# A change to a kernel

A Trainium2 kernel in raw Bass for eight cores. Each change is traced through the code before it is run; then its result is given, and at the end why.

## The inputs

From the reference program:

~~~python
kernel_name = 'mk_sandwich_d2_jaxref_1024_98ed29'
~~~

The reference program's inputs, by name, type and shape, before any split over the cores:

~~~text
L0_attn_x: float32 [16, 2048, 1024]
L0_attn_wq: float32 [1024, 256]
L0_attn_bq: float32 [256]
L0_attn_wqc: float32 [256, 896]
L0_attn_bqc: float32 [896]
L0_attn_wqr: float32 [1024, 128]
L0_attn_bqr: float32 [128]
L0_attn_wkv: float32 [1024, 256]
L0_attn_bkv: float32 [256]
L0_attn_wkr: float32 [1024, 128]
L0_attn_bkr: float32 [128]
L0_attn_wkc: float32 [256, 896]
L0_attn_bkc: float32 [896]
L0_attn_wv: float32 [256, 1024]
L0_attn_bv: float32 [1024]
L0_attn_wo: float32 [1024, 1024]
L0_attn_bo: float32 [1024]
L0_ffn_W_fc: float32 [4096, 1024]
L0_ffn_ln_w: float32 [4096]
L0_ffn_ln_b: float32 [4096]
L0_ffn_W_proj: float32 [1024, 4096]
L1_attn_w_qkv: float32 [1024, 3072]
L1_attn_w_out: float32 [1024, 1024]
L1_attn_b_out: float32 [1024]
L1_attn_mask_logits: float32 [33]
L1_ffn_q_node_w: float32 [15, 1024]
L1_ffn_q_node_b: float32 [15]
L1_ffn_q_w1: float32 [16, 1024, 64]
L1_ffn_q_b1: float32 [16, 64]
L1_ffn_q_w2: float32 [16, 64, 1024]
L1_ffn_q_b2: float32 [16, 1024]
L1_ffn_k_node_w: float32 [15, 1024]
L1_ffn_k_node_b: float32 [15]
L1_ffn_k_w1: float32 [16, 1024, 64]
L1_ffn_k_b1: float32 [16, 64]
L1_ffn_k_w2: float32 [16, 64, 1024]
L1_ffn_k_b2: float32 [16, 1024]
L1_ffn_v_node_w: float32 [15, 1024]
L1_ffn_v_node_b: float32 [15]
L1_ffn_v_w1: float32 [16, 1024, 64]
L1_ffn_v_b1: float32 [16, 64]
L1_ffn_v_w2: float32 [16, 64, 1024]
L1_ffn_v_b2: float32 [16, 1024]
~~~

## The kernel

This version passes the check below. Parts that the changes do not touch are left out, as marked.

~~~python
import math
import numpy as np
from contextlib import ExitStack
import concourse.bass as bass
import concourse.mybir as mybir
from concourse.bass_utils import run_bass_kernel_spmd
F32 = mybir.dt.float32
BF16 = mybir.dt.bfloat16
AF = mybir.ActivationFunctionType
ALU = mybir.AluOpType
AX = mybir.AxisListType
P = 128
S = 2048
D = 1024
NT = 16
NQB = 4
# ... lines 17 to 20 left out
NSCR = 6
# ... lines 22 to 24 left out
STG_KB, PT_KB, QZ_KB, POST_KB = 145, 153, 159, 179
TRI_KB, E16_KB, ONEROW_KB, MX_KB = 191, 191.25, 191.53125, 191.78125
EC_KB, SUM_KB, REC_KB, ROW_KB, G_KB, NW_KB = 192, 194, 196, 197, 199, 203
ONES_KB = 205.5
ARENA_KB = 206
class Queue:
# ... lines 31 to 34 left out
        self.items = []
        self.seen = {}
    def put(self, fn, after=(), signal=True, landing=None):
        most = {}
        for sem, val in flat(after):
            if val > most.get(sem.name, (sem, 0))[1]:
                most[sem.name] = (sem, val)
        waits = []
        for name, tok in most.items():
            if self.seen.get(name, 0) < tok[1]:
                self.seen[name] = tok[1]
                waits.append(tok)
        if landing is not None:
            self.items.append((fn, waits, (landing.sem, 16)))
            landing.count += 16
            return (landing.sem, landing.count)
        if signal:
            self.count += 1
            self.items.append((fn, waits, (self.sem, 1)))
            return (self.sem, self.count)
        self.items.append((fn, waits, None))
        return None
    def run(self, e):
        for fn, waits, inc in self.items:
            last = None
            if waits and self.attach and fn is not None:
                last = waits[-1]
# ... lines 62 to 67 left out
            if last is not None:
                ins.wait_op(last[0], last[1], "sem-ge")
# ... lines 70 to 85 left out
        self.idx = idx
        self.free = []
        self.ready = 0.0
class Side:
    def __init__(self):
        self.gens = []
    def add(self, gen):
        self.gens.append(gen)
    def step(self, n=1):
        for _ in range(n):
            for _ in range(len(self.gens)):
# ... lines 97 to 102 left out
                if waits is not True:
                    break
class Ctx:
    def __init__(self, nc, stack):
# ... lines 107 to 112 left out
        self.gp = Queue(sem("gp"), True)
        self.sp = Queue(sem("sp"), True)
        self.nland = 0
        self.arena = stack.enter_context(
            nc.sbuf_tensor("arena", [P, int(ARENA_KB * 512)], BF16))
        self.cols = stack.enter_context(nc.sbuf_tensor("cols", [P, 448], F32))
# ... lines 119 to 121 left out
        self.bank = [Bank(i) for i in range(8)]
        self.side = Side()
# ... lines 124 to 127 left out
    def landing(self):
        self.nland += 1
        return Landing(self.stack.enter_context(self.nc.semaphore(f"dma{self.nland}")))
    def bf(self, kb, n, p0=0, p1=P):
        o = int(round(kb * 512))
        return self.arena[p0:p1, o:o + n]
    def f32(self, kb, n, p0=0, p1=P):
        o = int(round(kb * 512))
        return self.arena[p0:p1, o:o + 2 * n].bitcast(F32)
    def col(self, n):
        o = self.ncol
        self.ncol += n
        assert self.ncol <= 448
        return self.cols[:, o:o + n]
# ... lines 142 to 145 left out
    def ps(self, b, n=1):
        return self.pall[:, b * 512:(b + n) * 512]
    def psbf(self, b):
        return self.pall[:, b * 512:(b + 1) * 512].bitcast(BF16)
    def mm(self, out, lhsT, rhs, start, stop, after=(), signal=False):
        return self.pe.put(lambda e: e.matmul(out, lhsT, rhs, start=start, stop=stop),
                           after, signal)
    def tr(self, out, in_, ident, after=(), signal=False):
        def f(e):
            with self.nc.allow_low_precision(reason="bf16 transpose"):
                return e.transpose(out, in_, ident)
        return self.pe.put(f, after, signal)
    def activ(self, out, in_, func, bias=0.0, scale=1.0, after=()):
        return self.act.put(
            lambda e: e.activation(out, in_, func, bias=bias, scale=scale), after)
    def tt(self, q, out, a, b, op, after=()):
        return q.put(lambda e: e.tensor_tensor(out, a, b, op), after)
# ... lines 163 to 168 left out
    def stt(self, q, out, a, s, b, op0, op1, after=()):
        return q.put(lambda e: e.scalar_tensor_tensor(out, a, s, b, op0, op1), after)
    def copy(self, q, out, in_, after=()):
        return q.put(lambda e: e.tensor_copy(out, in_), after)
    def red(self, out, in_, op, after=(), absval=None):
# ... lines 174 to 176 left out
    def memset(self, q, ap, v, after=()):
        return q.put(lambda e: e.memset(ap, v), after)
    def dmat(self, out, in_, landing, after=()):
        return self.sp.put(lambda e: e.dma_start_transpose(out, in_), after,
                           landing=landing)
    def dma(self, out, in_, landing, after=(), q=None):
        return (q or self.sp).put(lambda e: e.dma_start(out=out, in_=in_), after,
                                  landing=landing)
# ... lines 185 to 188 left out
    def idle(self):
        self.tick(0.3, 1, 0 if self.side.gens else 1)
# ... lines 191 to 193 left out
    def pause(self, us):
        until = self.now + us
        while self.now < until:
            yield True
# ... lines 198 to 223 left out
def v3(ap, a, b):
    return ap.rearrange("p (a b) -> p a b", a=a)
# ... lines 226 to 362 left out
def emit_consts(k):
    d = k.d
    k.tri = k.bf(TRI_KB, 128)
# ... lines 366 to 369 left out
    k.rec = k.bf(REC_KB, 512)
# ... lines 371 to 373 left out
    k.i16 = k.col(16)
    k.epsneg = k.col(1)
    k.half = k.col(1)
    z = k.memset(k.gp, k.onerow, 0.0)
    t = [k.memset(k.gp, k.ones, 1.0), k.memset(k.gp, k.epsneg, -0.5),
         k.memset(k.gp, k.half, 0.5), k.memset(k.gp, k.rec, 0.0),
         k.memset(k.gp, k.brow, 0.0),
         k.memset(k.gp, k.onerow[0:1, :], 1.0, [z])]
    k.t_ones = t[-1]
    k.bias = {}
    for n in ("l0_bq", "l0_bkv", "l0_bqc", "l0_bkc", "l0_bqr", "l0_bkr",
              "l1f_q_b1", "l1f_k_b1", "l1f_v_b1", "l0f_lnw"):
        k.bias[n] = k.col(INPUTS[n][1])
    k.nb = k.col(1)[0:80, :]
    k.cnegs = [[k.col(1) for _ in range(NT)] for _ in range(NSEQ)]
    k.scr = [dict(st=k.col(12), ag=k.col(2), ve=k.col(1), rs=k.col(1)) for _ in range(NSCR)]
    k.nscr = 0
    k.xr = [k.f32(POST_KB + 4 * i, 1024) for i in range(2)]
    k.xrl = [k.landing() for _ in range(2)]
    k.xst = [k.landing() for _ in range(2)]
    k.xrfree = [[], []]
    k.xnb = [k.bf(POST_KB + 8 + 2 * i, 1024) for i in range(2)]
    k.xnbfree = [[], []]
    k.xnbl = [k.landing() for _ in range(2)]
    k.ntile = 0
    k.ntilex = 0
    k.XT = v3(k.bf(XT_KB, 8 * S), 8, S)
    k.K = v3(k.bf(K_KB, 8 * S), 8, S)
    k.Q = v3(k.bf(Q_KB, 8 * S), 8, S)
    k.V = k.bf(V_KB, 16 * 1040)
    k.WO = v3(k.bf(WO_KB, 8 * 1024), 8, 1024)
    k.zt = [None] * NT
    k.xrbusy = [False, False]
# ... lines 407 to 415 stand in the diff
    k.t_tri = [k.dma(k.tri, d["c_tri"], k.landing(), q=k.gp),
               k.dma(k.e16, d["c_e16"], k.landing(), q=k.gp)]
    k.t_mx = k.dma(k.mx, d["c_mx"], k.landing(), q=k.gp)
def land(k, name):
    if name not in k.l:
        k.l[name] = k.landing()
    return k.l[name]
def tile_rows(t):
    return slice(t * P, (t + 1) * P)
def load_resid(k, src, t, after):
    i = k.ntile % 2
    k.ntile += 1
    while k.xrbusy[i]:
        yield True
    k.xrbusy[i] = True
    tok = k.dma(k.xr[i], src[tile_rows(t), :], k.xrl[i], [after, k.xrfree[i]])
    return i, tok
def emit_stats(k, halves, after, scale=None):
    s = k.scr[k.nscr % NSCR]
    k.nscr += 1
    a = k.dve.put(lambda e: e.bn_stats(s["st"][:, 0:6], halves[0]), after)
    b = k.dve.put(lambda e: e.bn_stats(s["st"][:, 6:12], halves[1]), ())
    c = k.dve.put(lambda e: e.bn_aggr(s["ag"], s["st"]), [a, b])
    if scale is None:
        e_ = k.ts(k.dve, s["ve"], s["ag"][:, 1:2], EPS, None, ALU.add, after=c)
    else:
        f = k.ts(k.dve, s["ve"], s["ag"][:, 1:2], scale, scale, ALU.mult, ALU.mult,
                 after=c)
        e_ = k.ts(k.dve, s["ve"], s["ve"], EPS, None, ALU.add, after=f)
    r = k.tt(k.gp, s["rs"], s["ve"], k.epsneg, ALU.pow, after=[e_, k.t_ones])
    return s, c, r
def emit_norm_tile(k, src, src_tok, t, xt_free, xout, lo=None):
    s, c, r = emit_stats(k, (src[:, 0:512], src[:, 512:1024]), src_tok)
    yield from k.pause(3.0)
# ... lines 450 to 452 left out
    a = k.ts(k.dve, xnb, src, s["ag"][:, 0:1], s["rs"], ALU.subtract, ALU.mult,
             after=[c, r, k.xnbfree[j]])
    done = [a]
    if lo is not None:
        done.append(lo["emit"](src, s, xnb, a))
    yield
    w = k.dmat(k.XT[:, :, tile_rows(t)], xnb, k.xnbl[j], [a, xt_free])
    k.xnbfree[j] = [w]
    if lo is not None:
        lo["tr"](t)
    xout[t] = w
    return done
def emit_post(k, ps, ps_tok, banks_give, t, xi, x_tok, seq, xt_free, xout, lo=None):
    s, c, r = emit_stats(k, (ps[:, 0:512], ps[:, 512:1024]), ps_tok)
    yield from k.pause(3.0)
    z = k.xr[xi]
    cn = k.cnegs[seq][t]
    a = k.stt(k.dve, z, ps, s["rs"], z, ALU.mult, ALU.add, after=[r, x_tok])
    banks_give(a)
    m = k.stt(k.dve, cn, s["ag"][:, 0:1], s["rs"], cn, ALU.mult, ALU.add, after=[c, r])
    st = k.dma(k.d["z"][seq][tile_rows(t), :], z, k.xst[xi], [a])
    k.zt[t] = st
    yield
    done = yield from emit_norm_tile(k, z, a, t, xt_free, xout, lo)
    k.xrfree[xi] = [st] + done
    k.xrbusy[xi] = False
# ... lines 479 to 485 stand in the diff
    sl = [[land(k, f"sum{i}{j}") for j in range(2)] for i in range(2)]
    steps = []
    for qb in range(NQB):
        for c in range(8):
            nk = 4 * qb + 4 if causal else 16
            for kt in range(nk):
                off = max(0, kt - 4 * qb) * 128 if causal else 0
                steps.append((qb, c, kt, off, kt == nk - 1))
    sbank = [(k.bank[0], k.bank[1]), (k.bank[2], k.bank[3])]
    k.ob = [k.bank[4], k.bank[5]]
    pt_free = k.zone.setdefault("pt", [[], [], []])
    stg_free = k.zone.setdefault("stg", [[], []])
    sum_toks = []
    state = {"npair": 0, "sum_toks": [], "evac": [], "late": None}
    k.zone.setdefault("sum", [])
    k.zone.setdefault("rec", [])
    k.zone["rec_used"] = False
    p_tok = {}
    def emit_s(i):
        qb, c, kt, off, last = steps[i]
        s = sbank[i % 2]
        n = 512 - off
        for h in range(2):
            lhs = k.K[64 * h:64 * h + 64, c, kt * 128:(kt + 1) * 128]
            rhs = k.Q[64 * h:64 * h + 64, c, qb * 512 + off:(qb + 1) * 512]
            out = k.ps(s[h].idx)[:, off:512]
            tok = k.mm(out, lhs, rhs, True, True,
                       [s[h].free, q_tok(qb), k_tok] if True else (), h == 1)
        k.last_qk = tok
        j = i % 3
        src = v3(k.ps(s[0].idx, 2), 2, 512)[:, :, off:512]
        dst = pt[j][:, :, off:512]
        e = k.activ(dst, src, AF.Exp, bias=bias_of(qb, c), scale=0.125,
# ... lines 519 to 529 stand in the diff
        vb = kt * 1040 + c * 130
        for h in range(2):
            ob = k.ob[h]
            tok = k.mm(k.ps(ob.idx)[:, off:512],
                       k.V[:, vb + 2 * h:vb + 2 * h + 128], pt[j][:, h, off:512],
                       kt == 0, last,
                       [p_tok[i], v_tok] + ([ob.free] if kt == 0 else []), h == 1)
        pt_free[j] = [tok]
        if not last:
# ... lines 539 to 545 stand in the diff
        swap_banks()
        qs = slice(qb * 512, (qb + 1) * 512)
        a = k.copy(k.gp, k.Q[0:64, c, qs], stg[par][0:64, 0:512], [w0])
        b = k.copy(k.dve, k.Q[64:128, c, qs], stg[par][64:128, 512:1024], [w1])
        s0 = k.dma(sums[2 * c:2 * c + 1, :], stg[par][64:65, 0:512], sl[par][0],
                   [w0, k.zone["sum"]])
        s1 = k.dma(sums[2 * c + 1:2 * c + 2, :], stg[par][63:64, 512:1024], sl[par][1],
                   [w1])
        stg_free[par] = [a, b, s0, s1]
# ... lines 555 to 561 stand in the diff
        ready = [b for b in k.xpool if b.ready <= k.now]
        if len(ready) < 2 or k.want:
            return
        for b in k.ob:
# ... lines 566 to 594 stand in the diff
        emit_recip()
    k.zone["vfree"] = [pt_free[j][0] for j in range(3)]
def emit_finish_qb(k, qb, r, evac, w_tok, load_src, load_after, seq, xt_free, xout,
# ... lines 598 to 604 stand in the diff
                   [r, b.free, k.t_ec, k.t_ones], True)
        yield
        o = k.tt(k.dve, k.Q[:, c, qs], k.Q[:, c, qs], k.ps(b.idx), ALU.mult,
                 [tok, evac])
        k.give([b], o, 1.6)
        oks.append(o)
    k.zone["rec"] = [tok]
    k.zone["rec_used"] = False
    yield from k.pause(1.0)
    live = []
    def tile_gen(t):
        xi, x_tok = yield from load_resid(k, load_src, t, load_after(t))
        banks = yield from k.take(2)
        ps = k.ps(banks[0].idx, 2)
        ts_ = tile_rows(t)
        n = 0
        for half in range(2):
            for c in range(9):
                hs = slice(half * 512, (half + 1) * 512)
                if c == 0:
                    tok = k.mm(ps[:, hs], k.onerow, k.brow[:, hs], True, False,
                               [b_.free for b_ in banks] + [w_tok, k.t_ones])
                else:
                    tok = k.mm(ps[:, hs], k.Q[:, c - 1, ts_], k.WO[:, c - 1, hs], False,
# ... lines 629 to 634 left out
        yield from emit_post(k, ps, tok, lambda a: k.give(banks, a, 2.2), t, xi, x_tok,
                             seq, xt_free, xout, lo)
        live.remove(t)
    for t in range(4 * qb, 4 * qb + 4):
        while len(live) > 1:
            yield True
        live.append(t)
        k.side.add(tile_gen(t))
        yield
    while live:
        yield True
    if after_tiles is not None:
        yield from after_tiles(qb)
A_KB = [dict(wq=32, wkv=36, wqr=40, wkr=44, cos=145, sin=149, wqc=153, wv=175),
        dict(wq=165, wkv=169, wqr=145, wkr=149, cos=153, sin=157, wqc=161, wv=175)]
def a_state(k, wstart):
    k.astate = {"w": {}, "xin": [None] * NT, "wstart": wstart}
def emit_a_weights(k, seq):
    d = k.d
    st = k.astate
    def wload(name, kb, kc, n, after=()):
        v = v3(k.bf(kb, kc * n), kc, n)
        tok = k.dma(v, d[name].rearrange("(c p) m -> p c m", p=P), land(k, name),
                    [st["wstart"], after], q=k.gp)
# ... lines 659 to 668 stand in the diff
                      q=k.gp)
# ... lines 670 to 679 stand in the diff
    st = k.astate
    st["start"] = start
    x = d["x_in"][seq]
# ... lines 683 to 701 stand in the diff
        src = xs[i]
        s, c, r = emit_stats(k, (src[:, 0:512], src[:, 512:1024]), x_tok[t])
        yield from k.pause(2.5)
        n = k.stt(k.dve, nmr[:, i:i + 1], s["ag"][:, 0:1], -1.0, s["rs"], ALU.mult,
                  ALU.mult, [c, r])
        a = k.activ(xb[i], src, AF.Identity, bias=nmr[:, i:i + 1], scale=s["rs"],
                    after=[n, bfree[i]])
        xfree[i] = [a]
# ... lines 710 to 717 stand in the diff
        while len(live) > 2:
            yield True
        live.append(t)
        k.side.add(tile(t))
        yield
def emit_block_a(k, seq, xout):
    d = k.d
    zone = k.zone
    if seq == 0:
        a_state(k, [])
        head = emit_a_start(k, 0, [])
        next(head)
# ... lines 730 to 736 stand in the diff
    start = [st_["start"], zone.get("end", [])]
    x = d["x_in"][seq]
    w = st_["w"]
    wload = st_["wload"]
    xin = st_["xin"]
    cosb, sinb = st_["cosb"], st_["sinb"]
    ct, st = st_["cos"], st_["sin"]
    wload("l0_wv", A_KB[seq]["wv"], 2, 1024, start)
# ... lines 745 to 751 stand in the diff
        for kc in range(nk):
            tok = k.mm(k.ps(b.idx), lhs(kc), rhs(kc), kc == 0, kc == nk - 1,
                       [after, b.free] if kc == 0 else (), kc == nk - 1)
        k.tick(1.76 if nk == 8 else 0.6, 2, 2)
# ... lines 756 to 766 stand in the diff
            for oc in range(2):
                b, tok = group(lambda kc: wv_[:, kc, oc * 128:(oc + 1) * 128],
                               lambda kc: k.XT[:, kc, cs], 8, [xts, wt])
                bs.append((b, tok))
# ... lines 771 to 773 left out
            a1 = k.stt(k.dve, t1, k.ps(bs[0][0].idx), k.bias[bname][:, 0:1],
                       cosb[:, cs], ALU.add, ALU.mult,
                       [bs[0][1], ct, rope_free[i], k.t_const, start])
            a2 = k.stt(k.dve, t2, k.ps(bs[1][0].idx), k.bias[bname][:, 1:2],
                       sinb[:, cs], ALU.add, ALU.mult, [bs[1][1], st])
            bs[0][0].free = [a1]
            bs[1][0].free = [a2]
            a3 = k.tt(k.dve, t1, t1, t2, ALU.add, [a1, a2])
# ... lines 782 to 788 stand in the diff
                b, tok = group(lambda kc: wv_[:, kc, oc * 128:(oc + 1) * 128],
                               lambda kc: k.XT[:, kc, cs], 8, [xts, wt])
                a = k.activ(dst[:, oc, cs], k.ps(b.idx), AF.Gelu,
                            bias=k.bias[bname][:, oc:oc + 1],
# ... lines 793 to 799 stand in the diff
    wload("l0_wkc", 145, 2, 896, [tr_done, pe_stage1])
    bvb = k.f32(149, 1024)
    bsrc = bass.AP(d["l0_bv"].tensor, d["l0_bv"].offset, [[0, P], [1, 1024]])
    t_bv = k.dma(bvb, bsrc, land(k, "bvb"), [tr_done, pe_stage1])
    state["ring"] = [k.bank[4], k.bank[5]]
    state["n"] = 0
    k.xpool = []
    bt = zone["vones"] = emit_vones(k, [start, tr_done, [tq[("l0_bkr", nq)] for nq in range(4)],
# ... lines 808 to 817 stand in the diff
                tok = k.mm(ps[:, hs], ckv[:, kc, tile_rows(t)], wvv[:, kc, hs], kc == 0,
                           kc == 1, [wvt, tq[("l0_bkv", t // 4)], s[half].free], kc == 1)
        out = dims(k.V[:, t * 1040:t * 1040 + 1], [[130, 8], [66, 2], [1, 64]])
        src = ps.rearrange("p (c h d) -> p c h d", c=8, h=2)
        a = k.tt(k.dve, out, src, bvb.rearrange("p (c h d) -> p c h d", c=8, h=2), ALU.add,
                 [tok, bt, start, t_bv])
        s[0].free = [a]
        s[1].free = [a]
        vtoks.append(a)
        k.tick(0.9, 1, 1)
        return tok
    sqb = [k.bf(POST_KB + 4 * i, S) for i in range(2)]
    sqfree = [k.xrfree[0] + k.xrfree[1], k.xrfree[0] + k.xrfree[1]]
    state["nsq"] = 0
    nmax = [k.named("a_q2", 4)[0:16, :],
            k.named("a_k2", 4)[0:16, :]]
    def norm_mms(c, dst, tok, first, last):
        i = state["nsq"] % 2
        state["nsq"] += 1
        sq = k.tt(k.dve, sqb[i], dst[:, c, :], dst[:, c, :], ALU.mult, [tok, sqfree[i]])
        def later():
            for nq in range(4):
                t_ = k.mm(k.ps(nq), k.e16[:, 14 - 2 * c:142 - 2 * c],
                          sqb[i][:, nq * 512:(nq + 1) * 512], first, last,
# ... lines 842 to 846 left out
    for idx, (wname, bname, src, dst, rb) in enumerate((
# ... lines 848 to 852 left out
        for c in range(7):
            for nq in range(NQB):
                cs = slice(nq * 512, (nq + 1) * 512)
                b, tok = group(lambda kc: wv_[:, kc, c * 128:(c + 1) * 128],
                               lambda kc: src[:, kc, cs], 2, [tq[(sb, nq)], wt])
                a = k.activ(dst[:, c, cs], k.ps(b.idx), AF.Gelu,
                            bias=k.bias[bname][:, c:c + 1],
                            after=[tok, start, pe_stage1, tr_done])
                b.free = [a]
                nc_ = 28 * idx + 4 * c + nq
                if nc_ >= 6 and nc_ % 5 == 0 and len(vtoks) < 11:
                    v_tile()
# ... lines 865 to 869 left out
        m = k.red(nmax[idx], v3(k.pall[0:16, 0:2048], 4, 512), ALU.max, [t_])
        for nq in range(4):
            k.bank[nq].free = [m]
    k2 = k.named("a_k2m", 1)[0:16, :]
    m1 = k.red(k2, nmax[1], ALU.max, [m])
    pr = k.named("a_pr", 64)
    pr16 = pr[0:16, :]
# ... lines 877 to 882 stand in the diff
    m4 = k.red(nb32, k.ps(0)[:, 0:64].rearrange("p (a b) -> p a b", b=2), ALU.max, [tok])
    k.bank[0].free = [m4]
    m5 = k.tt(k.gp, nb32, nb32, dims(k.half[:, 0:1], [[0, 32]]), ALU.pow, [m4])
    while len(vtoks) < NT:
        tok = v_tile()
        if len(vtoks) == NT - 1:
            m6 = k.ts(k.dve, nb32, nb32, -0.125, None, ALU.mult, after=[m5])
    a = vtoks[-1]
    wo_free = [tok, wdone]
    t_wo = k.dma(k.WO, d["l0_wo"].rearrange("(c p) m -> p c m", p=P), land(k, "l0_wo"),
                 [wo_free, a], q=k.gp)
    t_bo = k.dma(k.brow[0:1, :], d["l0_bo"], land(k, "brow"), [start, k.t_ones], q=k.gp)
# ... lines 895 to 897 left out
    k.xpool = [k.bank[6], k.bank[7]]
    for i in range(2):
        k.xrfree[i] = list(sqfree)
        k.xnbfree[i] = k.xnbfree[i] + list(sqfree)
    k.zone["pt"] = [[tok, wdone, tr_done] for _ in range(3)]
    k.zone["stg"] = [[tok, wdone, a, tr_done] for _ in range(2)]
    zone["v_done"] = [tok]
    def finish(qb, r, evac):
        while seq == 0 and qb == 3 and "qz_done" not in zone:
            yield True
        yield from emit_finish_qb(k, qb, r, evac, [t_wo, t_bo], x, lambda t: None,
# ... lines 909 to 915 stand in the diff
QCOL = {}
def quant_tile(k, m, i):
    if m == 0:
# ... lines 919 to 925 left out
    tok = k.dma(k.f32(QZ_KB + 4 * j, 1024), quant_tile(k, m, i), land(k, f"q{j}"), fr[j])
    return j, tok
def emit_quant_sum(k, m):
    acc = k.named(f"qacc{m}", 32)
    jobs = [quant_load(k, m, 0), quant_load(k, m, 1)]
    yield from k.pause(3.0)
    for i in range(32):
        j, tok = jobs.pop(0)
        a = k.red(acc[:, i:i + 1], k.f32(QZ_KB + 4 * j, 1024), ALU.add, [tok], absval=True)
# ... lines 935 to 937 left out
        yield from k.pause(SUM_US)
# ... lines 939 to 944 left out
    tok = k.mm(k.ps(b.idx)[:, 0:1], k.ones, acc[:, 0:1], True, True, [r, b.free, k.t_ones],
               True)
# ... lines 947 to 961 left out
def emit_quant_tiles(k):
    d = k.d
    zone = k.zone
# ... lines 965 to 986 left out
    state = {"over": False}
    zone["wfc_st"] = []
    zone["w2_st"] = []
    def sums():
# ... lines 991 to 1014 left out
        zone["uv_st"] = k.dma(d["uv"], uv, k.landing(), [uvt])
    k.bg.add(sums())
    n = 0
    for m in range(2):
        thr, tt_ = zone[f"thr{m}"]
        jobs = [quant_load(k, m, 0), quant_load(k, m, 1)]
        yield from k.pause(3.0)
        for i in range(32):
            o = n % nt
            n += 1
            while busy[o]:
# ... lines 1026 to 1028 left out
            halves = []
            for h in range(2):
                r = 2 * (n % 2) + h
                hs = slice(h * 512, (h + 1) * 512)
                a = k.ts(k.gp, t1[r], W[:, hs], thr[:, 1:2], None, ALU.is_lt,
                         after=[tok, tt_, t1free[r]])
                halves.append((r, hs, a))
            yield from k.pause(TERN_US)
            for r, hs, a in halves:
# ... lines 1038 to 1043 stand in the diff
            if m == 0:
                c, q = i // 4, i % 4
                wv = k.d["wfc"].rearrange("q p (c m) -> q p c m", c=8)
                otfree[o] = []
# ... lines 1048 to 1054 left out
    state["over"] = True
    while "uv_st" not in zone:
        yield True
    zone["qz_done"] = list(zone["qfree"]) + list(otfree) + [zone["uv_st"]]
def emit_prep_wqf(k):
    d = k.d
    zone = k.zone
    m = k.col(2)
    dead = [zone["wo"], zone["o"], zone["stg"], zone["pt"], zone["sum"]]
    tab = v3(k.f32(155, 512), 4, 128)
    lt = [k.dma(tab[0:33, 0, :], d["c_dftc"], k.landing(), dead),
# ... lines 1066 to 1072 stand in the diff
    a = k.dve.put(lambda e: e.reciprocal(m[0:33, 0:1], m[0:33, 0:1]), [a])
    a = k.tt(k.dve, m[0:33, 0:1], m[0:33, 0:1], m[0:33, 0:1], ALU.mult, [a])
    a = k.tt(k.dve, m[0:33, 0:1], m[0:33, 0:1], m[0:33, 1:2], ALU.mult, [a])
    b = k.ts(k.dve, tab[0:33, 2, :], tab[0:33, 0, :], m[0:33, 0:1], None, ALU.mult,
             after=[a, lt])
    c = k.ts(k.dve, tab[0:33, 3, :], tab[0:33, 1, :], m[0:33, 0:1], None, ALU.mult,
             after=[a])
    yield from k.pause(3.0)
# ... lines 1081 to 1083 left out
    tok = k.mm(k.ps(bk.idx)[:, 0:64], tab[0:33, 3, :], tab[0:33, 1, 0:64], False, True,
               (), True)
# ... lines 1086 to 1088 left out
    e0 = k.copy(k.dve, abd[0:64, 0:64], k.ps(bk.idx)[0:64, 0:64], [tok, z])
    e1 = k.copy(k.dve, abd[64:128, 64:128], k.ps(bk.idx)[64:128, 0:64], [tok, z])
    k.give([bk], e1, 1.5)
    yield from k.pause(1.5)
    out = k.bf(137, 1024)
    ofree = []
    wl = [land(k, "q0"), land(k, "q1")]
    Ws = [k.f32(129 + 4 * i, 1024) for i in range(2)]
    wfree = [dead, dead]
    def load(c):
# ... lines 1099 to 1104 stand in the diff
        for hh in range(2):
            (bk,) = yield from k.take()
            for q in range(4):
                dc_ = hh * 4 + q
                t_ = k.mm(k.ps(bk.idx)[:, q * 128:(q + 1) * 128],
                          W[:, dc_ * 128:(dc_ + 1) * 128], abd, True, True,
                          [toks[c], e0, e1, bk.free] if q == 0 else (), q == 3)
                yield
            e = k.copy(k.dve, out[:, hh * 512:(hh + 1) * 512], k.ps(bk.idx), [t_, ofree])
# ... lines 1114 to 1116 left out
        if c + 2 < 8:
            toks.append(load(c + 2))
# ... lines 1119 to 1123 left out
def emit_casts(k):
    k.cast = {}
    ls = [land(k, f"cast{c}") for c in range(8)]
    last = [[] for _ in ls]
# ... lines 1128 to 1134 left out
def emit_block_b(k, seq, xin, xout):
    d = k.d
    zone = k.zone
# ... lines 1138 to 1149 left out
    state = {}
# ... lines 1151 to 1171 left out
    for g in range(4):
        cs = slice(g * 512, (g + 1) * 512)
        while any(xin[t] is None for t in range(4 * g, 4 * g + 4)):
            k.idle()
        xts = [xin[t] for t in range(4 * g, 4 * g + 4)]
# ... lines 1177 to 1211 left out
        if g == 0:
            lo = k.f32(147, 1024)
            bc = []
            for nm, ap, row in (("u", ubc, 0), ("v", vbc, 1), ("l", lo, 2)):
                for h in range(2):
                    src = d["uv"][32 * h + row:32 * h + row + 1, :]
                    src = bass.AP(src.tensor, src.offset, [[0, P], [1, 512]])
                    bc.append(k.dma(ap[:, h * 512:(h + 1) * 512], src,
                                    land(k, f"bc{nm}{h}"),
                                    [zone["uv_st"], zone["wo"], zone["stg"],
                                     zone["pt"]]))
            vt = k.tt(k.dve, vbc, vbc, lo, ALU.add, bc)
            ty_free = [[vt], [vt]]
        bk = k.bank[3]
        while g > 0 and bk not in k.xpool:
# ... lines 1227 to 1234 left out
        m = k.ts(k.dve, mu4, k.ps(3)[:, 0:4], -1.0 / 4096.0, None, ALU.mult, after=[tok])
        v_ = k.ts(k.dve, v4, k.ps(3)[:, 4:8], 1.0 / 4096.0, EPS, ALU.mult, ALU.add)
        q_ = k.tt(k.dve, r4, mu4, mu4, ALU.mult, [m])
        v_ = k.tt(k.dve, v4, v4, r4, ALU.subtract, [v_, q_])
# ... lines 1239 to 1245 stand in the diff
            s = slots[tl % 2]
            ps = k.ps(s[0].idx, 2)
            xi, x_tok = k.main(load_resid(k, d["z"][seq], t, [k.zt[t]]))
            for hc in range(32):
                for half in range(2):
                    hs = slice(half * 512, (half + 1) * 512)
                    tok = k.mm(ps[:, hs], HG[:, hc, tl * 128:(tl + 1) * 128],
                               W2[:, hc, hs], hc == 0, hc == 31,
# ... lines 1254 to 1259 left out
            y1 = k.stt(k.dve, ty, ubc, mu4[:, tl:tl + 1], ps, ALU.mult, ALU.add,
# ... lines 1261 to 1263 left out
            y2 = k.stt(k.dve, ty, ty, r4[:, tl:tl + 1], vbc, ALU.mult, ALU.add, [y1, r_, vt])
            def post(t=t, ty=ty, y2=y2, xi=xi, x_tok=x_tok, xt_free=xt_free):
                def give(a_):
                    ty_free[t % 2] = [a_]
                yield from emit_post(k, ty, y2, give, t, xi, x_tok, seq, xt_free,
# ... lines 1269 to 1279 left out
def emit_block_c(k, seq, xin, xout):
    d = k.d
    zone = k.zone
# ... lines 1283 to 1296 left out
    ring = [k.bank[i] for i in (4, 5, 6, 7)]
# ... lines 1298 to 1304 left out
    for nq in range(NQB):
        cs = slice(nq * 512, (nq + 1) * 512)
        while any(xin[t] is None for t in range(4 * nq, 4 * nq + 4)):
            k.idle()
        xts = [xin[t] for t in range(4 * nq, 4 * nq + 4)]
# ... lines 1310 to 1340 left out
    k_tok = a
# ... lines 1342 to 1347 left out
    qtok = {}
# ... lines 1349 to 1353 left out
    state = {"n": 0}
    def emit_q(qb):
        cs = slice(qb * 512, (qb + 1) * 512)
        xts = [xin[t] for t in range(4 * qb, 4 * qb + 4)]
# ... lines 1358 to 1366 left out
        toks = []
# ... lines 1368 to 1413 left out
        qtok[qb] = toks
# ... lines 1415 to 1423 left out
    for t in range(NT):
        s = slots[t % 3]
        ps = k.ps(s[0].idx, 2)
        for half in range(2):
            hs = slice(half * 512, (half + 1) * 512)
# ... lines 1429 to 1440 left out
    t_wo = k.dma(k.WO, wide("l1_wo"), land(k, "c_wo"), wv_done, q=k.gp)
    if seq == 0:
        k.bg.add(emit_casts(k))
    k.xpool = [k.bank[6], k.bank[7]]
    k.bank[6].free = list(k.bank[6].free)
    xn32 = k.f32(QZ_KB + 6, 1024)
    lob = k.bf(QZ_KB + 10, 1024)
    XLT = v3(k.bf(QZ_KB + 12, 4096), 8, 512)
    G = k.bf(G_KB, S, 0, 80)
    fr = {"xn32": [wk_done], "lob": [wk_done], "xlt": [wk_done]}
    lot = {}
    def lo_emit(src, s, xnb, a):
        f = k.ts(k.dve, xn32, src, s["ag"][:, 0:1], s["rs"], ALU.subtract, ALU.mult,
                 after=[fr["xn32"]])
        g = k.tt(k.dve, lob, xn32, xnb, ALU.subtract, [f, a, fr["lob"]])
# ... lines 1456 to 1458 left out
    def lo_tr(t):
        w = k.dmat(XLT[:, :, (t % 4) * 128:(t % 4 + 1) * 128], lob, land(k, "lot"),
                   [lot["tok"], fr["xlt"]])
        fr["lob"] = [w]
# ... lines 1463 to 1468 stand in the diff
            [lot[t] for t in range(4 * qb, 4 * qb + 4)]
        n = 0
        for wgt, src in ((nwh, None), (nwl, None), (nwh, XLT)):
            for dc in range(8):
                rhs = k.XT[:, dc, cs] if src is None else XLT[:, dc, :]
                tok = k.mm(ps, wgt[:, dc, :], rhs, n == 0, n == 23,
# ... lines 1475 to 1481 left out
        g = k.ts(k.dve, G[:, cs], ps, k.nb, 0.0, ALU.add, ALU.is_ge, after=[tok])
# ... lines 1483 to 1485 left out
    lo = {"emit": lo_emit, "tr": lo_tr}
    zone["g_tok"] = [None] * NQB
    zone["sel"] = [None] * NQB
    def finish(qb, r, evac):
        return emit_finish_qb(k, qb, r, evac, [t_wo, t_bo], d["z"][seq],
# ... lines 1491 to 1494 left out
    def qtokens(qb):
        while qb not in qtok:
            k.idle()
        return qtok[qb]
    def btokens(qb):
        while qb not in btok:
            k.idle()
        return btok[qb]
    k.side.add(emit_q(1))
    def q_then_finish(qb, r, evac):
        if qb + 2 < NQB:
# ... lines 1506 to 1508 left out
        yield from finish(qb, r, evac)
# ... lines 1510 to 1518 left out
                k.give([b], zone["sel"][g], 1.4)
        if qb == 1:
            zone["vw1"] = k.dma(k.Q[:, :, 0:1024], d["h_l1f_v_w1"], land(k, "d_v1"),
# ... lines 1522 to 1528 stand in the diff
    d = k.d
    zone = k.zone
    W = {}
    def wload(f, i, a1, after):
        t1 = k.dma(a1, d[f"h_l1f_{f}_w{i}"], land(k, f"d_{f}{i}"),
                   [k.cast[f"l1f_{f}_w{i}"], after])
        W[(f, i)] = (a1, t1)
    W[("v", 1)] = (k.Q[:, :, 0:1024], zone["vw1"])
    late = [zone["vfree"], zone["stg"], zone["pt"], zone["sum"], zone["q_done"]]
    wload("v", 2, v3(k.bf(48, 8192), 8, 1024), [k.last_qk])
# ... lines 1539 to 1541 left out
    def b2load(f, kb, after):
        ap = k.bf(kb, 1024, 0, MXC)
        b2[f] = (ap, k.dma(ap, d[f"l1f_{f}_b2"], land(k, f"b2{f}"), after, q=k.gp))
    b2load("v", SUM_KB, late)
    G = k.bf(G_KB, S, 0, 80)
    HM = [v3(k.bf(STG_KB + 8 * i, 4096), 8, 512) for i in range(2)]
    hm_free = [[late], [zone["vfree"], zone["pt"], zone["q_done"]]]
    SEL = [k.bf(kb, 512, 0, MXC) for kb in SEL_KB]
    sel = zone["sel"]
    sel_st = [None] * 4
    MS = [v3(k.bf(kb, 4096), 8, 512) for kb in (QZ_KB + 12, POST_KB)]
# ... lines 1553 to 1556 left out
    acc_free = []
    accb_free = []
# ... lines 1559 to 1570 left out
    st = {"nh": 0, "no": 0, "ns": 1, "nsq": 0, "alt": 0}
# ... lines 1572 to 1592 left out
    def hidden(f, g):
# ... lines 1594 to 1596 left out
        cs = slice(g * 512, (g + 1) * 512)
        while gt[g] is None or any(xin[t] is None for t in range(4 * g, 4 * g + 4)):
            k.idle()
        xts = [xin[t] for t in range(4 * g, 4 * g + 4)]
# ... lines 1601 to 1612 left out
        toks = [sel[g]]
# ... lines 1614 to 1645 left out
    def out_fm(f, g, hd, dst, after, mx_dst, then):
        i, toks, _ = hd
        H = HM[i]
        cs = slice(g * 512, (g + 1) * 512)
# ... lines 1650 to 1652 left out
        for ds in range(8):
# ... lines 1654 to 1692 left out
    def out_v(g, hd):
        i, toks, _ = hd
# ... lines 1695 to 1698 left out
        for tl in range(4):
# ... lines 1700 to 1703 left out
            for half in range(2):
                hs = slice(half * 512, (half + 1) * 512)
# ... lines 1706 to 1734 left out
    for n in range(12):
# ... lines 1736 to 1754 left out
        elif f == "q":
            qtok = out_fm("q", g, hd, k.XT, [hd[2]], q2[:, g:g + 1],
# ... lines 1757 to 1769 left out
    rec = [k.named("b_mu", 4), k.named("b_r", 4)]
    def scores(qb):
        i = qb % 2
        cs = slice(qb * 512, (qb + 1) * 512)
        acc = None
        toks = []
        for kt in range(16):
            b = sring[sstate["n"] % 4]
            sstate["n"] += 1
            for dc in range(8):
                tok = k.mm(k.ps(b.idx), k.K[:, dc, kt * 128:(kt + 1) * 128],
                           k.XT[:, dc, cs], dc == 0, dc == 7,
                           [outtok["k"], outtok["q"], b.free] if dc == 0 else (), dc == 7)
            e = k.activ(Pm[i][:, kt, :], k.ps(b.idx), AF.Exp, bias=nb4[:, qb:qb + 1],
                        scale=1.0 / 32.0, after=[tok, btok[qb], pfree[i]])
            b.free = [e]
            toks.append(e)
            if kt == 0:
                acc = k.copy(k.dve, PS[i], Pm[i][:, kt, :], [e, psfree[i]])
            else:
                acc = k.tt(k.dve, PS[i], PS[i], Pm[i][:, kt, :], ALU.add, [e, acc])
            k.tick(2.1, 1)
            if norms:
                norms.pop(0)()
        ptok[qb] = (toks, acc)
        return tok
    def values(qb):
        i = qb % 2
        toks, acc = ptok[qb]
# ... lines 1799 to 1806 left out
        b.free = [r]
        for tl in range(4):
# ... lines 1809 to 1811 left out
            xi, x_tok = k.main(load_resid(k, d["z"][seq], t, [k.zt[t]]))
            for kt in range(16):
                for half in range(2):
                    hs = slice(half * 512, (half + 1) * 512)
# ... lines 1816 to 1821 left out
            def post(t=t, ps=ps, s=s, tok=tok, xi=xi, x_tok=x_tok, rc=rec[i][:, tl:tl + 1],
# ... lines 1823 to 1825 left out
                yield from k.pause(3.0)
                z = k.xr[xi]
                cn = k.cnegs[seq][t]
                a1 = k.tt(k.dve, sc["rs"], sc["rs"], rc, ALU.mult, [rr])
                a2 = k.stt(k.dve, z, ps, sc["rs"], z, ALU.mult, ALU.add, [a1, x_tok])
                s[0].free = [a2]
                s[1].free = [a2]
                a3 = k.stt(k.dve, sc["ve"], sc["ag"][:, 0:1], sc["rs"], cn, ALU.mult,
                           ALU.add, [a1, c])
                a4 = k.ts(k.dve, z, z, sc["ve"], None, ALU.subtract, after=[a2, a3])
                o = k.dma(d["y_out"][seq][tile_rows(t), :], z, k.xst[xi], [a4])
# ... lines 1837 to 1840 left out
                yield
            g = post()
            next(g)
            k.side.add(g)
# ... lines 1845 to 1851 stand in the diff
    scores(1)
# ... lines 1853 to 1861 stand in the diff
        k.idle()
    zone["end"] = [end, zone["d_last"]]
def emit_all(k):
    emit_consts(k)
    for seq in range(NSEQ):
        xb, xc, xd = [None] * NT, [None] * NT, [None] * NT
        emit_block_a(k, seq, xb)
        emit_block_b(k, seq, xb, xc)
        emit_block_c(k, seq, xc, xd)
        emit_block_d(k, seq, xd)
    for q in (k.sp, k.gp):
        q.put(None, k.outs)
def build_program():
    nc = bass.Bass("TRN2", target_bir_lowering=False)
    with ExitStack() as stack:
# ... lines 1877 to 1880 left out
        block.gpsimd(lambda e: k.gp.run(e))
# ... lines 1882 to 1898 left out
~~~

## The check

Each version is built for the chip and then run in the instruction-level simulator with its race detector on. The run must end, and the outputs must be finite and agree with the reference within bounds. A version can fail by a data race, a semaphore race, a deadlock, NaN or inf, wrong values, a read of memory that it has not written, or a refusal by the build. The simulator fills memory that was never written with NaN and refuses most reads of bytes that still belong to an earlier tile.

## Change 1, to the kernel above

~~~diff
--- before.py
+++ after.py
@@ -407,9 +407,11 @@
     k.l = {}
     k.zone = {}
     k.want = False
+def emit_biases(k):
+    d = k.d
+    k.t_const = [k.dma(ap, d[n], k.landing()) for n, ap in k.bias.items()]
 def emit_late_consts(k):
     d = k.d
-    k.t_const = [k.dma(ap, d[n], k.landing()) for n, ap in k.bias.items()]
     k.t_const.append(k.dma(k.nb, d["l1f_nb"], k.landing()))
     k.t_i16 = k.dma(k.i16[0:16, :], d["c_ident"][0:16, 0:16], k.landing())
     k.t_ec = k.dma(k.ec, d["c_ec"], k.landing(), q=k.gp)
@@ -479,7 +481,8 @@
 def emit_vones(k, after):
     v = dims(k.V[:, 64:65], [[130, 128], [1, 2]])
     return k.memset(k.gp, v, 1.0, after)
-def emit_attention(k, tag, causal, bias_of, bias_tok, q_tok, k_tok, v_tok, finish, rate):
+def emit_attention(k, tag, causal, bias_of, bias_tok, q_tok, k_tok, v_tok, finish, rate,
+                   act_copy=False):
     pt = [v3(k.bf(PT_KB + 2 * i, 1024), 2, 512) for i in range(3)]
     stg = [k.f32(STG_KB + 4 * i, 1024) for i in range(2)]
     sums = k.f32(SUM_KB, 512, 0, 16)
@@ -519,11 +522,15 @@
                     after=[tok, bias_tok(qb), pt_free[j]])
         s[0].free = [e]
         s[1].free = [e]
+        p_tok[i] = e
+        if qb == 0:
+            emit_mask(i)
+    def emit_mask(i):
+        qb, c, kt, off, last = steps[i]
         if causal and kt >= 4 * qb:
-            dd = pt[j][:, :, off:off + 128]
+            dd = pt[i % 3][:, :, off:off + 128]
             tri = dims(k.tri, [[0, 2], [1, 128]])
-            e = k.tt(k.dve, dd, dd, tri, ALU.mult, [e, k.t_tri])
-        p_tok[i] = e
+            p_tok[i] = k.tt(k.dve, dd, dd, tri, ALU.mult, [p_tok[i], k.t_tri])
     def emit_pv(i):
         qb, c, kt, off, last = steps[i]
         j = i % 3
@@ -539,7 +546,11 @@
             return
         par = state["npair"] % 2
         state["npair"] += 1
-        w0 = k.copy(k.dve, stg[par][:, 0:512], k.ps(k.ob[0].idx), [tok, stg_free[par]])
+        if act_copy:
+            w0 = k.activ(stg[par][:, 0:512], k.ps(k.ob[0].idx), AF.Identity,
+                         after=[tok, stg_free[par]])
+        else:
+            w0 = k.copy(k.dve, stg[par][:, 0:512], k.ps(k.ob[0].idx), [tok, stg_free[par]])
         w1 = k.copy(k.dve, stg[par][:, 512:1024], k.ps(k.ob[1].idx), [tok, stg_free[par]])
         k.ob[0].free = [w0]
         k.ob[1].free = [w1]
@@ -555,7 +566,7 @@
         state["sum_toks"] += [s0, s1]
         state["evac"] += [a, b]
         if c == 7:
-            state["late"] = [3, qb, state["sum_toks"], state["evac"]]
+            state["late"] = [3, qb, state["sum_toks"], state["evac"], 0]
             state["sum_toks"] = []
             state["evac"] = []
     def swap_banks():
@@ -566,29 +577,36 @@
             b.ready = k.now + 2.0
         k.xpool, k.ob = k.ob, ready
     def emit_recip():
-        n, qb, toks, evac = state["late"]
+        n, qb, toks, evac, part = state["late"]
         if n > 0:
             state["late"][0] -= 1
             return
-        state["late"] = None
-        while k.zone["rec_used"]:
-            k.idle()
-        k.zone["rec_used"] = True
-        rec = k.rec[0:16, :]
+        if part == 0:
+            while k.zone["rec_used"]:
+                k.idle()
+            k.zone["rec_used"] = True
+        cols = slice(part * 128, (part + 1) * 128)
         def frec(e):
             with k.nc.allow_low_precision(reason="recip"):
-                return e.reciprocal(rec, sums)
+                return e.reciprocal(k.rec[0:16, cols], sums[:, cols])
         r = k.dve.put(frec, [toks, k.zone["rec"]])
+        if part < 3:
+            state["late"][4] += 1
+            return
+        state["late"] = None
         k.zone["sum"] = [r]
         k.side.add(finish(qb, r, evac))
     for i in range(len(steps)):
         emit_s(i)
+        if i >= 1 and steps[i - 1][0]:
+            emit_mask(i - 1)
         if i >= 2:
             emit_pv(i - 2)
         if state["late"]:
             emit_recip()
-        rs, rb = rate(steps[i][0], i)
+        rs, rb = rate(steps[i][0], i, causal and steps[i][2] >= 4 * steps[i][0])
         k.tick(0.55 + 0.55 * (512 - steps[i][3]) / 512, rs, rb)
+    emit_mask(len(steps) - 1)
     emit_pv(len(steps) - 2)
     emit_pv(len(steps) - 1)
     while state["late"]:
@@ -598,7 +616,7 @@
                    lo=None, after_tiles=None):
     qs = slice(qb * 512, (qb + 1) * 512)
     oks = []
-    yield from k.pause(2.0)
+    yield from k.pause(7.0 if qb == NQB - 1 else 2.0)
     for c in range(8):
         (b,) = yield from k.take()
         tok = k.mm(k.ps(b.idx), k.ec[:, c * 128:(c + 1) * 128], k.rec, True, True,
@@ -659,10 +677,13 @@
         st["w"][name] = (v, tok)
     st["wload"] = wload
     at = A_KB[seq]
+    if seq == 0:
+        k.identb = k.bf(113, 128)
+        k.t_identb = k.dma(k.identb, d["c_ident"], k.landing(), q=k.gp)
+        wload("l0_wq", at["wq"], 8, 256)
+        yield
+        wload("l0_wkv", at["wkv"], 8, 256)
     wload("l0_wqr", at["wqr"], 8, 256)
-    yield
-    if seq == 0:
-        st["wstart"] = [st["x3"]]
     st["cosb"] = k.bf(at["cos"], S)
     st["sinb"] = k.bf(at["sin"], S)
     st["cos"] = k.dma(st["cosb"], d["c_cos"], land(k, "cos"), st["wstart"],
@@ -670,10 +691,11 @@
     st["sin"] = k.dma(st["sinb"], d["c_sin"], land(k, "sin"), st["wstart"],
                       q=k.gp)
     wload("l0_wkr", at["wkr"], 8, 256)
-    wload("l0_wq", at["wq"], 8, 256)
-    wload("l0_wkv", at["wkv"], 8, 256)
     if seq == 0:
         emit_late_consts(k)
+    else:
+        wload("l0_wq", at["wq"], 8, 256)
+        wload("l0_wkv", at["wkv"], 8, 256)
     wload("l0_wqc", at["wqc"], 2, 896)
 def emit_a_start(k, seq, start):
     d = k.d
@@ -683,19 +705,19 @@
     for t in range(NT):
         k.t_cneg = k.memset(k.dve, k.cnegs[seq][t], 0.0)
     xs = [k.f32(97 + 4 * i, 1024) for i in range(4)]
-    xb = [k.bf(52 + 2 * i, 1024) for i in range(4)]
+    xb = [k.bf(kb, 1024) for kb in ((G_KB, G_KB + 2, POST_KB + 8, POST_KB + 10) if seq else
+                                    (52, 54, 56, 58))]
     xl = [land(k, f"pre{i}") for i in range(4)]
     bl = [land(k, f"preb{i}") for i in range(4)]
     nmr = k.named("a_nmr", 4)
     xfree = [[st["wstart"]] for _ in range(4)]
-    bfree = [[start] for _ in range(4)]
+    bfree = [[st["wstart"]] for _ in range(4)]
     x_tok = {}
     def load(t):
         i = t % 4
         x_tok[t] = k.dma(xs[i], x[tile_rows(t), :], xl[i], xfree[i])
     for t in range(4):
         load(t)
-    st["x3"] = x_tok[3]
     live = []
     def tile(t):
         i = t % 4
@@ -710,8 +732,22 @@
         if t + 4 < NT:
             load(t + 4)
         yield
-        w = k.dmat(k.XT[:, :, tile_rows(t)], xb[i], bl[i], [a, start])
-        bfree[i] = [w]
+        while not start and seq:
+            yield True
+        if seq == 0:
+            yield from k.pause(1.5)
+            b = k.bank[6 + t % 2]
+            for dc in range(8):
+                ds = slice(dc * 128, (dc + 1) * 128)
+                tok = k.tr(k.psbf(b.idx)[:, ds], xb[i][:, ds], k.identb,
+                           [a, k.t_identb, b.free] if dc == 0 else (), dc == 7)
+            w = k.activ(k.XT[:, :, tile_rows(t)], v3(k.psbf(b.idx), 8, 128), AF.Identity,
+                        after=[tok])
+            b.free = [w]
+            bfree[i] = [tok]
+        else:
+            w = k.dmat(k.XT[:, :, tile_rows(t)], xb[i], bl[i], [a, start])
+            bfree[i] = [w]
         st["xin"][t] = w
         live.remove(t)
     for t in range(NT):
@@ -730,7 +766,8 @@
         k.side.add(head)
         first = emit_a_weights(k, 0)
         next(first)
-        while k.astate["xin"][2] is None:
+        emit_biases(k)
+        while k.astate["xin"][3] is None:
             k.idle()
         next(first, None)
     st_ = k.astate
@@ -745,7 +782,7 @@
     k.xpool = []
     cq = v3(k.bf(129, 2 * S), 2, S)
     ckv = v3(k.bf(137, 2 * S), 2, S)
-    state = {"n": 0, "ring": list(k.bank)}
+    state = {"n": 0, "ring": k.bank[0:6] if seq == 0 else list(k.bank)}
     def group(lhs, rhs, nk, after):
         b = state["ring"][state["n"] % len(state["ring"])]
         state["n"] += 1
@@ -756,11 +793,7 @@
         return b, tok
     tq = {}
     rope_free = [[], []]
-    for nq in range(NQB):
-        while any(xin[t] is None for t in range(4 * nq, 4 * nq + 4)):
-            k.idle()
-        cs = slice(nq * 512, (nq + 1) * 512)
-        xts = [xin[t] for t in range(4 * nq, 4 * nq + 4)]
+    def rotary(nq, cs, xts):
         for name, bname, dst in (("l0_wqr", "l0_bqr", k.Q), ("l0_wkr", "l0_bkr", k.K)):
             wv_, wt = w[name]
             bs = []
@@ -782,7 +815,9 @@
             a = k.activ(dst[:, 7, cs], t1, AF.Gelu, after=[a3, start])
             rope_free[i] = [a]
             tq[(bname, nq)] = a
-            tr_done = a3
+            state["tr"] = a3
+        return tok
+    def content(nq, cs, xts):
         for name, bname, dst in (("l0_wq", "l0_bq", cq), ("l0_wkv", "l0_bkv", ckv)):
             wv_, wt = w[name]
             for oc in range(2):
@@ -793,7 +828,15 @@
                             after=[tok, k.t_const, start])
                 b.free = [a]
                 tq[(bname, nq)] = a
-                pe_stage1 = tok
+        return tok
+    for nq in range(NQB):
+        while any(xin[t] is None for t in range(4 * nq, 4 * nq + 4)):
+            k.idle()
+        cs = slice(nq * 512, (nq + 1) * 512)
+        xts = [xin[t] for t in range(4 * nq, 4 * nq + 4)]
+        for part in ((content, rotary) if seq == 0 else (rotary, content)):
+            pe_stage1 = part(nq, cs, xts)
+        tr_done = state["tr"]
         if seq == 0 and nq == 1:
             k.bg.add(emit_quant_all(k))
     k.drain()
@@ -808,10 +851,11 @@
                                         [tq[("l0_bqr", nq)] for nq in range(4)]])
     wvv, wvt = w["l0_wv"]
     vtoks = []
+    vslots = [(k.bank[6], k.bank[7])]
     def v_tile():
         t = len(vtoks)
-        s = (k.bank[6], k.bank[7])
-        ps = k.ps(6, 2)
+        s = vslots[t % len(vslots)]
+        ps = k.ps(s[0].idx, 2)
         for half in range(2):
             hs = slice(half * 512, (half + 1) * 512)
             for kc in range(2):
@@ -877,6 +921,9 @@
     m2 = k.ts(k.dve, nmax[0], nmax[0], k2, None, ALU.mult, after=[m1])
     m3 = k.tt(k.dve, v3(pr16, 4, 16), dims(nmax[0], [[1, 4], [0, 16]]),
               dims(k.i16[0:16, :], [[0, 4], [1, 16]]), ALU.mult, [m2, k.t_i16])
+    vslots.append((k.bank[4], k.bank[5]))
+    while len(vtoks) < NT - 3:
+        v_tile()
     tok = k.mm(k.ps(0)[:, 0:64], k.ones[0:16, :], pr16, True, True,
                [m3, k.t_ones, k.bank[0].free], True)
     nb32 = k.named("a_nb", 32)
@@ -909,7 +956,7 @@
                                   seq, [pe_stage1, zone.get("qz_done", [])], xout)
     emit_attention(k, "a", True, lambda qb, c: nb32[:, qb * 8 + c:qb * 8 + c + 1],
                    lambda qb: m6, lambda qb: qk[0], qk[1], a, finish,
-                   lambda qb, i: (1, 2))
+                   lambda qb, i, diag: (1, 1 if diag and qb else 3), act_copy=seq == 0)
     if seq == 0:
         while "qz_done" not in zone:
             k.tick(0.5, 1, 2)
@@ -1038,6 +1085,8 @@
                 b = k.stt(k.dve, ot[o][:, hs.start // 512, :], W[:, hs], thr[:, 0:1], t1[r], ALU.is_gt,
                           ALU.subtract, [tok, a, tt_, otfree[o]])
                 t1free[r] = [b]
+                if hs.start == 0:
+                    yield
             zone["qfree"][j] = [b]
             if i + 2 < 32:
                 jobs.append(quant_load(k, m, i + 2))
@@ -1066,7 +1115,7 @@
           k.dma(tab[0:33, 1, :], d["c_dfts"], k.landing(), dead),
           k.dma(m[0:33, 0:1], d["l1_mask"], k.landing()),
           k.dma(m[0:33, 1:2], d["c_dftk"], k.landing())]
-    yield
+    yield from k.pause(20.0)
     a = k.activ(m[0:33, 0:1], m[0:33, 0:1], AF.Exp, scale=-1.0, after=lt)
     yield
     a = k.ts(k.dve, m[0:33, 0:1], m[0:33, 0:1], 1.0, None, ALU.add, after=[a])
@@ -1099,6 +1148,7 @@
         return k.dma(Ws[c % 2], d["l1_wqT"][c * 128:(c + 1) * 128, :], wl[c % 2],
                      wfree[c % 2])
     toks = [load(0), load(1)]
+    yield from k.pause(12.0)
     for c in range(8):
         W = Ws[c % 2]
         ev = []
@@ -1239,7 +1289,7 @@
         r_ = k.tt(k.gp, r4, v4, dims(k.epsneg, [[0, 4]]), ALU.pow, [v_])
         bk.free = [m, v_]
         k.xpool = [bk]
-        if seq == 0 and g == 0:
+        if seq == 0 and g == 1:
             k.bg.add(emit_prep_wqf(k))
         for tl in range(4):
             t = 4 * g + tl
@@ -1463,6 +1513,7 @@
         lot[t] = w
     def route(qb):
         cs = slice(qb * 512, (qb + 1) * 512)
+        yield from k.pause(9.0)
         (b,) = yield from k.take()
         ps = k.ps(b.idx)[0:80, :]
         need = [xout[t] for t in range(4 * qb, 4 * qb + 4)] + \
@@ -1522,7 +1573,7 @@
                                 [zone["o"], k.cast["l1f_v_w1"]])
     emit_attention(k, "c", False,
                    lambda qb, c: nbias[qb % 2][:, c:c + 1], btokens, qtokens, k_tok, [a],
-                   q_then_finish, lambda qb, i: (2 if qb and i % 4 == 0 else 1, 1))
+                   q_then_finish, lambda qb, i, diag: (2 if qb and i % 4 == 0 else 1, 1))
     while k.bg.gens:
         k.tick(0.3, 0, 1)
 def emit_block_d(k, seq, xin):
@@ -1845,7 +1896,7 @@
         pfree[i] = [tok]
         return tok
     if seq + 1 < NSEQ:
-        a_state(k, [qtok, acc_free])
+        a_state(k, [qtok, acc_free, accb_free])
         for _ in emit_a_weights(k, seq + 1):
             pass
     scores(0)
@@ -1853,9 +1904,10 @@
     values(0)
     scores(2)
     values(1)
-    send = scores(3)
+    xstart = []
     if seq + 1 < NSEQ:
-        k.side.add(emit_a_start(k, seq + 1, [send]))
+        k.side.add(emit_a_start(k, seq + 1, xstart))
+    xstart.append(scores(3))
     values(2)
     end = values(3)
     while any(k.xrbusy):
~~~

### Trace

1. Hunks in order.
   - `emit_biases` takes the bias loads out of `emit_late_consts`.
   - `emit_attention`: `emit_mask` is split from `emit_s`. `act_copy` moves `w0` to ScalarE. `emit_recip` works in four 128-column parts.
   - `rate` takes three arguments; the last-block pause is 7.0.
   - `emit_a_weights`: new `k.identb` at 113 KB and a new load order for seq 0.
   - `emit_a_start`: `xb` addresses for seq 1, `bfree`, and PE transposes in banks 6 and 7 for seq 0.
   - `emit_block_a`: six-bank ring for seq 0, `rotary`/`content`, `pe_stage1`, `state["tr"]`, and `vslots` with banks 4 and 5.
   - Quant tiles: one extra yield. `emit_prep_wqf`: later start and pauses. `route`: pause 9.0.
   - `emit_block_d`: `accb_free` in `wstart`; `xstart` is filled after `scores(3)`.

2. Biases. `k.t_const` is now created in `emit_biases`, called after `next(first)`. `emit_late_consts` only appends, and it runs in the later `next(first, None)`. The list exists first, and `emit_late_consts` keeps its `d = k.d`.

3. Is every diagonal tile masked exactly once before PV? With qb 0, `emit_s(i)` calls `emit_mask(i)`, and the loop skips it because `steps[i - 1][0]` is 0. With qb≥1, iteration i masks i-1, and `emit_pv(i - 2)` follows a mask issued at iteration i-1. The last step is masked after the loop, before its `emit_pv`. At i=32 (first step of qb 1, after 8*4=32 steps) the predecessor is qb 0 and is skipped. The buffer is `pt[i % 3]`; `emit_s(i)` writes another slot. `emit_pv` waits on the replaced `p_tok[i]`. Once each.

4. `w0` on ScalarE reads `k.ob[0]`; `w1` on VectorE reads `k.ob[1]`. The Trainium skill's PSUM page has two engines collide only on the same bank and quadrant, and these are two banks. The output is fp32 SBUF. Readers of the first half, `a` and `s0`, wait on `w0`; `b` and `s1` wait on `w1`. `k.ob[0].free = [w0]` holds the next PV. The Q overwrite by `a` is behind `w0`, which is behind the PV token, itself later on PE than every QK of that block.

5. Can next-block sums overwrite `sums` between the reciprocal parts? Let pv of the last qb-0 step be issued at iteration i. `emit_recip` counts 3→0 at i, i+1, i+2, and parts 0..3 fall at i+3..i+6. Block qb 1 has 8 steps for c=0, so its first `s0` is issued at i+8, after `k.zone["sum"] = [r]`. `s1` names only `w1`, but it follows `s0` on the sync queue, which already waited. Non-causal blocks have 16 steps, so the gap is wider. `cols` is local to each call, so each closure keeps its own value. `r` of part 3 carries the largest VectorE count, and the trailing `while state["late"]` drains the parts.

6. `identb`: 128 bf16 is 256 bytes at 113 KB; `xs[3]` ends at 109+4=113 KB. `k.i16` is an F32 column loaded from `c_ident` on the sync queue, so the source is fp32; a cast needs GpSimd's queue, and `q=k.gp` supplies it. The slice `[0:16, 0:16]` implies a larger source; its full shape is not printed. Writers of that area later in block A (Q content) wait on `tr_done` and `pe_stage1`. Both follow the nq=3 matmuls, which wait on `xts`, which wait on the transposes.

7. Transposes in seq 0. `k.psbf` is 1024 bf16, eight 128-wide outputs, one 2 KiB bank. The first waits `[a, k.t_identb, b.free]`; the last signals. The Trainium skill says a transpose writes its input dtype uncast, and unit step with even 4-byte-aligned runs lands correctly; each run is 256 bytes. It clears the bank's bits, but nothing accumulates there. `XT[p, dc, r]` receives xb[r, 128dc+p], as `dmat` gave. Tile t=0 uses bank 6, t=1 bank 7, and t=2 waits for `w` of t=0. The ring is `k.bank[0:6]`, so groups stay off banks 6 and 7. `bfree[i] = [tok]` protects `xb[i]` for t+4. `k.xpool` is empty for the quant job.

8. Does the start stall? `next(first)` emits `identb` and `wq`, then yields. `idle` steps tiles 0 to 3 to `xin[3]`. The remaining weights are then issued before any group looks them up. Every token waited on belongs to an instruction already emitted, so no cycle can form.

9. `content` then `rotary` for seq 0: the final `pe_stage1` is the rotary token, the last on PE; for seq 1 it is the content token, again last. For seq 0, `wkc` at 145 and `bvb` at 149 replace cos and sin, both read before `a3`, held in `state["tr"]`. Names such as `ct`, `st`, `w` are enclosing variables already set.

10. `vslots`: the second pair is appended after all ring groups, and bank 4/5 `.free` hold their activations. V tiles wait on `s[half].free`, and `k.ps(s[0].idx, 2)` spans banks 4 and 5. The early loop stops at 13, so the later loop still passes `NT - 1` and defines `m6`. Attention reads the same Bank objects, so `ob.free` names the V evacuation.

11. Seq 1 `xb`: 199–203 and 187–191 KB. Earlier users include G and `xnb`. `wstart` carries `qtok`, a PE token behind the block D inputs, whose tokens are the `xnb` transposes. `xr` ends at 187. Other block D buffers (`accb`, `SEL_KB`) are left out; `accb_free` is now a wait. The XT write waits for `start`: `while not start and seq` holds the tile until `xstart` has the `scores(3)` token. Later `xnb` writes follow `sqfree`, PE tokens after those DMAs.

12. Can `scr` slots be reused too soon with tiles now alive during `scores(3)`? At most three tiles are live. Load t+4 waits on `a` of t, so stats t+6 follow ACT reads of t. Posts of `values(2)` follow `scores(3)` matmuls, which waited on exps queued behind those ACT reads, given their early emission.

13. `route` pauses 9 more before reading XLT. Block C has 128 steps per block at about 1.1, roughly 140, against a finish well below that by the printed pauses and matmuls, so the next block's `lo_tr` should come later. The exact yields are left out. `emit_prep_wqf` starts at g=1 with 32 of added pauses; the projection of g=1 and two groups of block B remain, though its consumer's wait is not printed. The quant yield falls after `t1free[r]` is set, and its tuple values are local.

14. Weighing. No certain fault is found. The riskiest new access is seq 1 `xb` over G and `xnb`, closed by `bfree = [[st["wstart"]] ...]` with `a_state(k, [qtok, acc_free, accb_free])`. Residual risk is a left-out block D buffer or the later `prep` emission, either a data race. The forecast is a pass.

Verdict before the run: it passes the check (chance of passing: 75 in 100).

### Result

The version failed with a data race.

~~~text
RaceCondition: Single-core race (core 0)
WRITE(cols) without proper synchronization with prior op READ(cols) which is Activation instruction #1478, but this WRITE is only synchronized with Activation instructions through #1477.
Prior Instruction I-3352 : ACT Activation wait:S[dma11]>=48 out=[dt.bfloat16@arena_set+101888:[[105472, 128], [1, 1024]]] in=[dt.float32@arena_set+24832:[[52736, 128], [1, 1024]], dt.float32@cols_set+225:[[448, 128], [1, 1]], dt.float32@cols_set+192:[[448, 128], [1, 1]], 0] func=ActivationFunctionType.Identity  update:S[act]++1
Current Instruction I-948 :  PL TensorTensor wait:S[dve]>=2123 out=[dt.float32@cols_set+192:[[448, 128], [1, 1]]] in=[dt.float32@cols_set+191:[[448, 128], [1, 1]], dt.float32@cols_set+16:[[448, 128], [1, 1]]] op=AluOpType.pow  update:S[gp]++1
  Fi
~~~

## Trying a fix

ScalarE read #1478 takes column 192, `s["rs"]`, as its scale. Its output is at element 101888, 199 KB, so it is seq 1's `xb[0]`; `dma11>=48` is likely the third transpose on `preb0`, hence tile 12. GpSimd's I-948 is the `pow` refilling that slot six `emit_stats` calls later. Its `dve>=2123` reaches ScalarE only through #1477; the message is cut after that. Step 12 relied on load t+4, but tiles 12 to 15 have none, and on exps of `scores(3)`, which do not cover this late read. Adding the generator before `scores(3)` changes how tiles and `values` posts share six slots. A repair must order the refill behind the ScalarE reader. Recording that reader in the slot covers every interleaving in which it is emitted before the refill; other printed `rs` readers are VectorE instructions, ordered before `e_` when emitted before it.

~~~diff
--- before.py
+++ after.py
@@ -387,5 +387,6 @@
     k.nb = k.col(1)[0:80, :]
     k.cnegs = [[k.col(1) for _ in range(NT)] for _ in range(NSEQ)]
-    k.scr = [dict(st=k.col(12), ag=k.col(2), ve=k.col(1), rs=k.col(1)) for _ in range(NSCR)]
+    k.scr = [dict(st=k.col(12), ag=k.col(2), ve=k.col(1), rs=k.col(1), use=[])
+             for _ in range(NSCR)]
     k.nscr = 0
     k.xr = [k.f32(POST_KB + 4 * i, 1024) for i in range(2)]
@@ -445,5 +446,5 @@
                  after=c)
         e_ = k.ts(k.dve, s["ve"], s["ve"], EPS, None, ALU.add, after=f)
-    r = k.tt(k.gp, s["rs"], s["ve"], k.epsneg, ALU.pow, after=[e_, k.t_ones])
+    r = k.tt(k.gp, s["rs"], s["ve"], k.epsneg, ALU.pow, after=[e_, k.t_ones, s["use"]])
     return s, c, r
 def emit_norm_tile(k, src, src_tok, t, xt_free, xout, lo=None):
@@ -729,4 +730,5 @@
         a = k.activ(xb[i], src, AF.Identity, bias=nmr[:, i:i + 1], scale=s["rs"],
                     after=[n, bfree[i]])
+        s["use"] = [a]
         xfree[i] = [a]
         if t + 4 < NT:
~~~

The `pow` now waits for the `act` count of the slot's last ScalarE reader, so the write at column 192 follows #1478. No column or arena space is added. The token belongs to an instruction already emitted, so the wait adds no cycle. Stale tokens from seq 0 are harmless. The remaining risk is a second race that this one hid, in the new seq 1 buffers or in a left-out consumer. A pass is likely. Chance of passing: 80 in 100.

The patched version passed the check.

The run confirms that ordering the `pow` behind the slot's recorded ScalarE reader removes the race and uncovers no second fault; the patched version was not run on a chip. The patch cures the fault and keeps the whole change. A refill, and the GpSimd work queued behind it, may now wait for the activation. The run does not show which call, likely a `values` post, refilled the slot. The pass covers the issue order of this program, and the lines in which the block D posts draw the slots are left out.

## Why change 1 failed

The deciding rule comes from code and message: a rewrite of a shared slot must be ordered after the slot's last read on another engine. Before the change no printed wait ordered a refill by a block D post after a prelude activation in general. Load t+4 gives such an order only where it comes before the refill, and the last four tiles have no such load. The place of `k.side.add` after `scores(3)` likely kept the refill late enough.

The Trainium skill says engines are ordered only by semaphores. On a chip (not run) ACT could therefore scale t = 12 by another tile's value; whether timing shows it is open.

The trace in hindsight. Step 12 asked the right question and closed it wrongly. It said "Load t+4 waits on `a` of t, so stats t+6 follow ACT reads of t".

The guard is `if t + 4 < NT:`, and past it stats t+6 is not a prelude tile either. That sentence counted the six calls as if they came from one stream, while `emit_post`, and likely the block D posts through `sc`, draw from the same `k.nscr`. Only t = 13, 14 and 15 follow t = 12 in the prelude, so at least three of the six calls come from outside it. For a `values` post no printed wait covers the t = 12 activation; a post of the next block A would be ordered after it through the `XT` transposes and the matmuls that wait on them.

The step did turn to the posts of `values(2)`, but its claim that the exps are "queued behind those ACT reads, given their early emission" is false for t = 12. `while not start and seq:` holds each tile until `scores(3)` has been emitted, and `while len(live) > 2:` keeps at most three tiles live. Only t = 0 to 2 can therefore be activated before that point, and the t = 12 activation is queued after every exp of `scores(3)`.

The same slot code stood in the passing kernel, where its protection was likely that issue placement put other waits in front of each refill, not a wait of its own. The change lets up to three tiles run their stats during `scores(3)`, and the patched version supplies the missing wait.

Step 14 named `xb` over G as the riskiest access and missed the `rs` column.

To carry over. When a change moves a generator relative to others that share a rotating scratch ring, count the ring's calls across all of them and find, for the last trips too, the wait that orders each cross-engine read before the slot's rewrite.
